# A change to a kernel

A Trainium2 kernel in Tile for eight cores. Each change is traced through the code before it is run; then its result is given, and at the end why.

## The inputs

From the reference program:

~~~python
kernel_name = 'mk_macaron_d2_jaxref_r8_83d8ac'
~~~

The reference program's inputs, by name, type and shape, before any split over the cores:

~~~text
L0_attn_x: bfloat16 [16, 512, 128]
L0_attn_Wq: bfloat16 [128, 128]
L0_attn_bq: bfloat16 [128]
L0_attn_Wk: bfloat16 [128, 128]
L0_attn_bk: bfloat16 [128]
L0_attn_Wv: bfloat16 [128, 128]
L0_attn_bv: bfloat16 [128]
L0_attn_Wo: bfloat16 [128, 128]
L0_attn_bo: bfloat16 [128]
L0_ffn_router_w: bfloat16 [128, 8]
L0_ffn_w1: bfloat16 [8, 128, 256]
L0_ffn_w3: bfloat16 [8, 128, 256]
L0_ffn_w2: bfloat16 [8, 256, 128]
L1_attn_ln_w: bfloat16 [128]
L1_attn_ln_b: bfloat16 [128]
L1_attn_W_qkv: bfloat16 [128, 384]
L1_attn_b_qkv: bfloat16 [384]
L1_attn_W_proj: bfloat16 [128, 128]
L1_attn_b_proj: bfloat16 [128]
L1_ffn_Wg: bfloat16 [128, 8]
L1_ffn_bg: bfloat16 [8]
L1_ffn_W1: bfloat16 [8, 128, 512]
L1_ffn_b1: bfloat16 [8, 512]
L1_ffn_W2: bfloat16 [8, 512, 128]
L1_ffn_b2: bfloat16 [8, 128]
~~~

## The kernel

This version passes the check below.

~~~python
import concourse.bass as bass
import concourse.tile as tile
from concourse import mybir
BF = mybir.dt.bfloat16
HF = mybir.dt.float16
F32 = mybir.dt.float32
AF = mybir.ActivationFunctionType
OP = mybir.AluOpType
AX = mybir.AxisListType
P = 128
NB = 2
NT = 4
T = 512
E = 8
EPS = 1e-5
SCALE = 1.0 / (8.0 ** 0.5)
SHIFT1 = 30.0
def input_shard_spec():
    return {"L0_attn_x": (("core_a", "core_b", "hbm"), None, None)}
class Pipeline:
    def __init__(self):
        self.now = 0
        self.items = []
        self.bg = []
    def at(self, delay, fn):
        self.items.append((self.now + delay, delay, len(self.items), fn))
    def tick(self, steps=1):
        due = sorted((i for i in self.items if i[0] <= self.now), key=lambda i: i[:3])
        self.items = [i for i in self.items if i[0] > self.now]
        for i in due:
            i[3]()
        for _ in range(steps):
            self.step()
        self.now += 1
    def step(self):
        while self.bg:
            ready, gen = self.bg[0]
            if not ready():
                return
            if next(gen, self) is not self:
                return
            self.bg.pop(0)
    def drain_bg(self):
        while self.bg:
            if not self.bg[0][0]():
                self.tick(0)
            self.step()
    def flush(self):
        while self.items:
            self.tick(0)
def kernel(tc, ins, outs):
    nc = tc.nc
    V, S, G, PE, SY = nc.vector, nc.scalar, nc.gpsimd, nc.tensor, nc.sync
    ET = mybir.EngineType
    from contextlib import ExitStack
    ctx = ExitStack()
    with ctx:
        cp = ctx.enter_context(tc.sbuf_pool(name="consts", bufs=1))
        wk = ctx.enter_context(tc.sbuf_pool(name="work", bufs=3))
        sm = ctx.enter_context(tc.sbuf_pool(name="small", bufs=4))
        pp = ctx.enter_context(tc.sbuf_pool(name="probs", bufs=4))
        pmm = ctx.enter_context(tc.psum_pool(name="mm", bufs=1))
        py = ctx.enter_context(tc.psum_pool(name="y", bufs=2))
        pm = ctx.enter_context(tc.psum_pool(name="misc", bufs=2))
        xb = cp.tile([P, NB * NT, P], BF, name="xb")
        rw = cp.tile([P, E], BF, name="rw")
        w1 = cp.tile([P, E, 256], BF, name="w1")
        w3 = cp.tile([P, E, 256], BF, name="w3")
        w2 = cp.tile([P, E, 2, P], BF, name="w2")
        def ldx(b):
            SY.dma_start(out=xb[:, b * NT:(b + 1) * NT, :],
                         in_=ins["L0_attn_x"][b].rearrange("(p t) h -> p t h", t=NT))
        ldx(0)
        SY.dma_start(out=rw[:], in_=ins["L0_ffn_router_w"][:, :])
        for (a, z) in ((0, 2), (2, 8)):
            SY.dma_start(out=w1[:, a:z], in_=ins["L0_ffn_w1"][a:z].rearrange("e h f -> h e f"))
            SY.dma_start(out=w3[:, a:z], in_=ins["L0_ffn_w3"][a:z].rearrange("e h f -> h e f"))
            SY.dma_start(out=w2[:, a:z], in_=ins["L0_ffn_w2"][a:z].rearrange("e (f c) h -> f e c h", f=P))
            if a == 0:
                ldx(1)
        wraw = cp.tile([P, 4, P], BF, name="wraw")
        bcols = cp.tile([P, 6], BF, name="bcols")
        wqkv1 = cp.tile([P, 3 * P], BF, name="wqkv1")
        wproj1 = cp.tile([P, P], BF, name="wproj1")
        bob = cp.tile([P, 2, P], BF, name="bob")
        b2 = cp.tile([P, P], BF, name="b2")
        wgx = cp.tile([P, E], BF, name="wgx")
        wgb = cp.tile([P, E], BF, name="wgb")
        W1x = cp.tile([P, E, 512], BF, name="W1x")
        W1b = cp.tile([P, E, 512], BF, name="W1b")
        W2 = cp.tile([P, E, 4, P], BF, name="W2")
        for i, n in enumerate(("Wq", "Wk", "Wv", "Wo")):
            SY.dma_start(out=wraw[:, i, :], in_=ins["L0_attn_" + n][:, :])
        colsrc = [ins["L0_attn_bq"], ins["L0_attn_bv"],
                  ins["L1_attn_b_qkv"][0:128], ins["L1_attn_b_qkv"][256:384],
                  ins["L1_attn_ln_w"], ins["L1_attn_ln_b"]]
        with nc.allow_non_contiguous_dma(reason="bias columns"):
            for i, s_ in enumerate(colsrc):
                SY.dma_start(out=bcols[:, i:i + 1], in_=s_.rearrange("(p o) -> p o", o=1))
        SY.dma_start(out=bob[:, 0, :], in_=ins["L0_attn_bo"][:].partition_broadcast(P))
        SY.dma_start(out=bob[:, 1, :], in_=ins["L1_attn_b_proj"][:].partition_broadcast(P))
        SY.dma_start(out=wqkv1[:], in_=ins["L1_attn_W_qkv"][:, :])
        SY.dma_start(out=wproj1[:], in_=ins["L1_attn_W_proj"][:, :])
        S.preload_act_table_set("silu_and_others")
        mhalf = cp.tile([P, 8], F32, name="mhalf")
        G.memset(mhalf[:], -0.5)
        ident = cp.tile([P, P], BF, name="ident")
        G.memset(ident[:], 0.0)
        G.affine_select(out=ident[:], in_=ident[:], compare_op=OP.not_equal, fill=1.0, base=0,
                        pattern=[[-1, P]], channel_multiplier=1)
        identh = cp.tile([P, P], HF, name="identh")
        sel = cp.tile([P, E, P], BF, name="sel")
        cTb = [cp.tile([P, T], HF, name="cTb%d" % i) for i in range(4)]
        ncT = [0]
        V.memset(sel[:], 0.0)
        for t_ in cTb[0:2]:
            V.memset(t_[:], 0.0)
        V.tensor_copy(identh[:], ident[:])
        onesz = cp.tile([P, 160], HF, name="onesz")
        vzb = [cp.tile([P, NT * 4, 160], HF, name="vzb%d" % i) for i in range(NB)]
        wgh = cp.tile([P, E], HF, name="wgh")
        W1 = cp.tile([P, E, 512], HF, name="W1")
        cnt = [0]
        def bank():
            i = cnt[0]
            cnt[0] += 1
            return pmm.tile([P, T], F32, name="mb%d" % (i % 4), tag="mb%d" % (i % 4), offset=2048 * (i % 4))[:]
        def pair():
            cnt[0] += cnt[0] % 2
            i = cnt[0]
            cnt[0] += 2
            i = i // 2 % 2
            return pmm.tile([P, 2, T], F32, name="mp%d" % i, tag="mp%d" % i, offset=4096 * i)
        def mm1(out, lhsT, rhs, start=True, stop=True, **kw):
            PE.matmul(out, lhsT, rhs, start=start, stop=stop, **kw)
        pl = Pipeline()
        def stats(src, res):
            st = sm.tile([P, NT, 6], F32, name="st")
            mv = sm.tile([P, NT, 2], F32, name="mv")
            ve = sm.tile([P, NT], F32, name="ve")
            rstd = sm.tile([P, NT], F32, name="rstd")
            for t in range(NT):
                V.bn_stats(st[:, t, :], src[:, t, :])
            yield
            for t in range(NT):
                V.bn_aggr(mv[:, t, :], st[:, t, :])
            V.tensor_scalar(ve[:], mv[:, :, 1], EPS, None, OP.add)
            G.tensor_tensor(rstd[:], ve[:], mhalf[:, 0:NT], OP.pow)
            yield
            yield
            res += [mv, rstd]
        def normT(src, mv, rs, res, natural=False, const=False, act=False):
            xn = wk.tile([P, NT, P], HF, name="xn")
            tp = pm.tile([P, NT, P], HF, name="tp", tag="misc")
            xT = wk.tile([P, T], HF, name="xT", bufs=4)
            for t in range(NT):
                V.tensor_scalar(xn[:, t, :], src[:, t, :], mv[:, t, 0:1], rs[:, t:t + 1], OP.subtract, OP.mult)
            if const:
                V.memset(xn[:, :, P - 1:P], 1.0)
            yield
            for t in range(NT):
                PE.transpose(tp[:, t, :], xn[:, t, :], identh[:])
            yield
            o, i = (xT[:].rearrange("h (p t) -> h t p", t=NT), tp[:]) if natural else \
                (xT[:], tp[:].rearrange("p t q -> p (t q)"))
            if act:
                S.activation(o, i, AF.Copy)
            else:
                V.tensor_copy(o, i)
            yield
            res.append(xT)
        def route(xT, wr, eps, res):
            lp = pm.tile([P, NT, E], F32, name="lp", tag="misc")
            for t in range(NT):
                mm1(lp[:, t, :], xT[:, t * P:(t + 1) * P], wr[:])
            yield
            l = sm.tile([P, NT, E], F32, name="l")
            V.tensor_copy(l[:], lp[:])
            m8 = sm.tile([P, NT, E], F32, name="m8")
            for t in range(NT):
                V.max(m8[:, t, :], l[:, t, :])
            d = sm.tile([P, NT, E], F32, name="d")
            V.tensor_tensor(d[:], l[:], m8[:, :, 0:1].to_broadcast([P, NT, E]), OP.subtract)
            th = sm.tile([P, NT, E], F32, name="th")
            msk = sm.tile([P, NT, E], F32, name="msk")
            V.tensor_tensor(msk[:], l[:], m8[:, :, 1:2].to_broadcast([P, NT, E]), OP.is_ge)
            yield
            S.activation(th[:], d[:], AF.Tanh, scale=0.5)
            yield
            den = sm.tile([P, NT, E], F32, name="den")
            V.tensor_scalar(den[:], th[:], -1.0, 1.0, OP.mult, OP.add)
            V.reciprocal(den[:], den[:])
            ex = sm.tile([P, NT, E], F32, name="ex")
            V.scalar_tensor_tensor(ex[:], th[:], 1.0, den[:], OP.add, OP.mult)
            em = sm.tile([P, NT, E], F32, name="em")
            V.tensor_tensor(em[:], ex[:], msk[:], OP.mult)
            s2 = sm.tile([P, NT], F32, name="s2")
            V.tensor_reduce(s2[:], em[:], AX.X, OP.add)
            if eps:
                s8 = sm.tile([P, NT], F32, name="s8")
                V.tensor_reduce(s8[:], ex[:], AX.X, OP.add)
                V.scalar_tensor_tensor(s2[:], s8[:], eps, s2[:], OP.mult, OP.add)
            r2 = sm.tile([P, NT], F32, name="r2")
            V.reciprocal(r2[:], s2[:])
            comb = sm.tile([P, NT, E], F32, name="comb")
            V.scalar_tensor_tensor(comb[:], em[:], 0.5, r2[:].unsqueeze(2).to_broadcast([P, NT, E]), OP.mult, OP.mult)
            cb = sm.tile([P, NT, E], HF, name="cb")
            V.tensor_copy(cb[:], comb[:])
            yield
            ctp = pm.tile([E, NT, P], HF, name="ctp", tag="misc")
            for t in range(NT):
                PE.transpose(ctp[:, t, :], cb[:, t, :], identh[:])
            yield
            cT = cTb[ncT[0] % 4]
            ncT[0] += 1
            V.tensor_copy(cT[0:E, :], ctp[:].rearrange("p t q -> p (t q)"))
            yield
            res += [comb, cT]
        def gate(xT, cT, e, direct):
            bc = pm.tile([P, T], F32, name="bc", tag="misc")
            mm1(bc[:], sel[:, e, :], cT[:])
            xw = wk.tile([P, T], HF, name="xw", bufs=7)
            if direct:
                V.tensor_tensor(xw[:], bc[:], xT[:], OP.mult)
            else:
                cbc = wk.tile([P, T], HF, name="cbc")
                S.activation(cbc[:], bc[:], AF.Copy)
                G.tensor_tensor(xw[:], cbc[:], xT[:], OP.mult)
            return xw
        def ffn0_pre(xin, res, act=False):
            r = []
            yield from stats(xin, r)
            yield from normT(xin, r[0], r[1], r, act=act)
            xT = r[2]
            yield from route(xT, rw, 0.0, r)
            res += [xT, r[4], {e: gate(xT, r[4], e, True) for e in range(2)}]
            yield
        def ffn0(xin, xout, pre, done):
            xT, cT, xw = pre
            y = py.tile([P, NT, P], F32, name="y", tag="y")
            for e in range(E):
                for fc in range(2):
                    g = bank()
                    mm1(g, w1[:, e].rearrange("h (f c) -> h c f", c=2)[:, fc, :], xT[:])
                    sg = wk.tile([P, T], HF, name="sg", bufs=4)
                    S.activation(sg[:], g, AF.Silu)
                    ne = 2 + fc if e == 0 else e + 3
                    if (e == 0 or fc == 0) and ne < E:
                        xw[ne] = gate(xT, cT, ne, False)
                    def up(e=e, fc=fc, sg=sg):
                        u = bank()
                        mm1(u, w3[:, e].rearrange("h (f c) -> h c f", c=2)[:, fc, :], xw[e][:])
                        h = wk.tile([P, T], HF, name="h", bufs=5)
                        V.tensor_tensor(h[:], u, sg[:], OP.mult)
                        def down():
                            for t in range(NT):
                                mm1(y[:, t, :], h[:, t * P:(t + 1) * P], w2[:, e, fc, :],
                                    start=(e == 0 and fc == 0 and t == 0), stop=(e == E - 1 and fc == 1),
                                    skip_group_check=True)
                            if e == E - 1 and fc == 1:
                                V.tensor_tensor(xout[:], y[:], xin[:], OP.add)
                                done()
                        pl.at(2, down)
                    pl.at(1, up)
                    yield
        def ffn1_pre(x, res):
            r = []
            yield from stats(x, r)
            yield from normT(x, r[0], r[1], r, const=True)
            yield from route(r[2], wgh, 1e-8, r)
            yb = pm.tile([P, NT, P], F32, name="yb", tag="misc")
            for t in range(NT):
                mm1(yb[:, t, :], r[4][:, t * P:(t + 1) * P], b2[:])
            yield
            V.tensor_tensor(x[:], yb[:], x[:], OP.add)
            res += [r[2], r[3]]
        def ffn1(x, pre, done, out_bf=None):
            xT, comb = pre
            for e in range(E):
                ys = []
                for fh in range(2):
                    g = pair()
                    for c in range(2):
                        mm1(g[:, c, :], W1[:, e].rearrange("h (f c) -> h c f", c=4)[:, fh * 2 + c, :], xT[:])
                    h = wk.tile([P, 2, T], HF, name="h1", bufs=4)
                    S.activation(h[:], g[:], AF.Gelu_apprx_tanh)
                    def down(e=e, fh=fh, h=h, ys=ys):
                        if fh == 0:
                            ys.append(py.tile([P, NT, P], F32, name="y1", tag="y"))
                        y = ys[0]
                        for t in range(NT):
                            for c in range(2):
                                mm1(y[:, t, :], h[:, c, t * P:(t + 1) * P], W2[:, e, fh * 2 + c, :],
                                    start=fh == 0 and t == 0 and c == 0, stop=fh == 1 and c == 1,
                                    skip_group_check=True)
                        if fh == 1:
                            dst = x if (out_bf is None or e < E - 1) else out_bf
                            for t in range(NT):
                                V.scalar_tensor_tensor(dst[:, t, :], y[:, t, :], comb[:, t, e:e + 1], x[:, t, :],
                                                       OP.mult, OP.add)
                            if e == E - 1:
                                done()
                    pl.at(2, down)
                    yield
        def qkv(zT, wq, wk_, wv, L, b, res):
            QT = wk.tile([P, 8, T], HF, name="QT", bufs=2)
            KT = wk.tile([P, T], HF, name="KT", bufs=2)
            qa = wk.tile([P, T], HF, name="qa", bufs=2)
            p = pm.tile([P, T], F32, name="qp", tag="misc")
            mm1(p[:], wq[:], zT[:])
            yield
            V.tensor_scalar(qa[:], p[:], bt[:, 2 * L:2 * L + 1], None, OP.add)
            p = pm.tile([P, T], F32, name="kp", tag="misc")
            mm1(p[:], wk_[:], zT[:])
            for s in range(4):
                V.tensor_scalar(QT[:, s, :], qa[:], ms[:, s:s + 1], None, OP.mult)
            yield
            V.tensor_copy(KT[:], p[:])
            for s in range(4, 8):
                V.tensor_scalar(QT[:, s, :], qa[:], ms[:, s:s + 1], None, OP.mult)
            vp = pm.tile([P, NT, P], F32, name="vp", tag="misc")
            for t in range(NT):
                mm1(vp[:, t, :], zT[:, t * P:(t + 1) * P], wv)
            yield
            Vz = vzb[b]
            V.tensor_copy(Vz[:].rearrange("p t (s w) -> p (t s) w", w=40)[:, :, 0:8],
                          vp[:].rearrange("p t (h d) -> p (t h) d", d=8))
            res += [QT, KT, Vz]
        def av(acc, lhs, s, kt, rhs, cols, first, last):
            for j in range(4):
                mm1(acc[32 * j:32 * j + 32, cols], lhs(kt * 4 + j, s), rhs(j), start=first, stop=last,
                    skip_group_check=True)
        def ones_l(kj, s):
            return onesz[:, 32 * s:32 * s + 32]
        def proj(O, Z, wo, x, done, natural=False):
            r = wk.tile([P, T], F32, name="r", bufs=2)
            o = wk.tile([P, T], F32, name="o", bufs=2)
            oT = wk.tile([P, T], HF, name="oT", bufs=2)
            V.tensor_copy(r[:], Z[:])
            V.tensor_copy(o[:], O[:])
            def norm(c):
                V.reciprocal(r[:, c], r[:, c])
                V.tensor_tensor(oT[:, c], o[:, c], r[:, c], OP.mult)
            for i in range(4):
                pl.at(i + 1, lambda i=i: norm(slice(i * P, i * P + P)))
            def fin():
                y = pm.tile([P, NT, P], F32, name="yo", tag="misc")
                for t in range(NT):
                    l = oT[:].rearrange("c (p t) -> c t p", t=NT)[:, t, :] if natural else oT[:, t * P:(t + 1) * P]
                    mm1(y[:, t, :], l, wo)
                V.tensor_tensor(x[:], y[:], x[:], OP.add)
                done()
            pl.at(6, fin)
        def attn0_pre(x, b, res, act=False):
            r = []
            yield from stats(x, r)
            yield from normT(x, r[0], r[1], r, natural=True, act=act)
            yield from qkv(r[2], wq0, wk0, wv0[:], 0, b, res)
            G.tensor_tensor(x[:], x[:], bout[:, 0:1, :].to_broadcast([P, NT, P]), OP.add)
        def attn0(x, pre, done):
            QT, KT, Vz = pre
            O = py.tile([P, T], F32, name="O", tag="y")
            Z = py.tile([P, T], F32, name="Z", tag="y")
            for s in range(4):
                for kp in range(2):
                    Pb = pp.tile([P, 4, 2, 160], BF, name="p0", tag="p0")
                    ws = (160, 160 if kp == 0 else 128)
                    for jj in range(2):
                        g = pair()
                        for kk in range(2):
                            kt = kp * 2 + kk
                            for c in range(2):
                                r = slice(64 * c, 64 * c + 64)
                                mm1(g[:, c, kk * 160:kk * 160 + ws[kk]], KT[r, kt * P:(kt + 1) * P],
                                    QT[r, 4 * jj + s, kt * P:kt * P + ws[kk]])
                        w_ = sum(ws)
                        S.activation(Pb[:, jj::2].rearrange("p j k q -> p j (k q)")[:, :, 0:w_],
                                     g[:, :, 0:w_], AF.Exp, scale=SCALE)
                        eng = V
                        if kp == 0:
                            d = Pb[:, jj::2]
                            eng.tensor_tensor(d, d, mask[:].unsqueeze(1).unsqueeze(1).to_broadcast([P, 2, 2, 160]),
                                              OP.mult)
                        else:
                            for kk in range(2):
                                d = Pb[:, jj::2, kk, 0:ws[kk]]
                                eng.tensor_tensor(d, d, mask[:, 0:ws[kk]].unsqueeze(1).to_broadcast([P, 2, ws[kk]]),
                                                  OP.mult)
                        if jj == 1:
                            def unit(s=s, kp=kp, Pb=Pb, ws=ws):
                                for acc, lhs in ((O, lambda kj, s: Vz[:, kj, 32 * s:32 * s + 32]), (Z, ones_l)):
                                    for kk in range(2):
                                        kt = kp * 2 + kk
                                        av(acc, lhs, s, kt, lambda j: Pb[:, j, kk, 0:ws[kk]],
                                           slice(kt * P, kt * P + ws[kk]), s == 0 and kt == 0, s == 3 and kt == 3)
                                if s == 3 and kp == 1:
                                    proj(O, Z, wo0[:], x, done, natural=True)
                            pl.at(3, unit)
                        yield
        def attn1_pre(x, b, res):
            r = []
            yield from stats(x, r)
            mv, rs = r
            vz = sm.tile([P, NT], F32, name="vz")
            V.tensor_tensor(vz[:], rs[:], rs[:], OP.mult)
            V.tensor_tensor(vz[:], vz[:], mv[:, :, 1], OP.mult)
            V.tensor_scalar(vz[:], vz[:], EPS, None, OP.add)
            rs2 = sm.tile([P, NT], F32, name="rs2")
            G.tensor_tensor(rs2[:], vz[:], mhalf[:, 0:NT], OP.pow)
            yield
            yield
            r12 = sm.tile([P, NT], F32, name="r12")
            V.tensor_tensor(r12[:], rs2[:], rs[:], OP.mult)
            yield from normT(x, mv, r12, r)
            for t in range(NT):
                z = wk.tile([P, P], F32, name="z")
                V.tensor_scalar(z[:], x[:, t, :], mv[:, t, 0:1], rs[:, t:t + 1], OP.subtract, OP.mult)
                G.tensor_tensor(z[:], z[:], bout[:, 1, :], OP.add)
                G.tensor_tensor(x[:, t, :], x[:, t, :], z[:], OP.add)
            yield from qkv(r[2], wq1, wk1, wv1[:], 1, b, res)
        def attn1(x, pre, done):
            QT, KT, Vz = pre
            O = py.tile([P, T], F32, name="O", tag="y")
            Z = py.tile([P, T], F32, name="Z", tag="y")
            for s in range(4):
                for kt in range(NT):
                    Pb = pp.tile([P, 4, T], BF, name="p1", tag="p1")
                    for jj in range(2):
                        g = pair()
                        for c in range(2):
                            r = slice(64 * c, 64 * c + 64)
                            mm1(g[:, c, :], KT[r, kt * P:(kt + 1) * P], QT[r, 4 * jj + s, :])
                        S.activation(Pb[:, jj::2, :], g[:], AF.Exp, bias=-SHIFT1, scale=SCALE)
                        if jj == 1:
                            def unit(s=s, kt=kt, Pb=Pb):
                                for acc, lhs in ((O, lambda kj, s: Vz[:, kj, 32 * s:32 * s + 32]), (Z, ones_l)):
                                    av(acc, lhs, s, kt, lambda j: Pb[:, j, :], slice(0, T),
                                       s == 0 and kt == 0, s == 3 and kt == NT - 1)
                                if s == 3 and kt == NT - 1:
                                    proj(O, Z, wproj1[:], x, done)
                            pl.at(2, unit)
                        yield
        wq0 = cp.tile([P, P], BF, name="wq0")
        wk0 = cp.tile([P, P], BF, name="wk0")
        wq1 = cp.tile([P, P], HF, name="wq1")
        wk1 = cp.tile([P, P], HF, name="wk1")
        wv0 = cp.tile([P, P], BF, name="wv0")
        wo0 = cp.tile([P, P], BF, name="wo0")
        wv1 = cp.tile([P, P], HF, name="wv1")
        bc32 = cp.tile([P, 6], F32, name="bc32")
        bt = cp.tile([P, 4], F32, name="bt")
        btb = cp.tile([P, 4], BF, name="btb")
        bout = cp.tile([P, 2, P], F32, name="bout")
        ms = cp.tile([P, 8], F32, name="ms")
        mask = cp.tile([P, 160], BF, name="mask")
        def load_late():
            SY.dma_start(out=wgx[0:P - 1, :], in_=ins["L1_ffn_Wg"][0:P - 1, :])
            SY.dma_start(out=wgx[P - 1:P, :], in_=ins["L1_ffn_bg"][:].rearrange("(o e) -> o e", o=1))
            SY.dma_start(out=wgb[0:P - 1, :], in_=ins["L1_ffn_Wg"][P - 1, :].partition_broadcast(P - 1))
            SY.dma_start(out=b2[0:E, :], in_=ins["L1_ffn_b2"][:, :])
            SY.dma_start(out=W1x[0:P - 1], in_=ins["L1_ffn_W1"][:, 0:P - 1, :].rearrange("e h f -> h e f"))
            SY.dma_start(out=W1x[P - 1:P], in_=ins["L1_ffn_b1"][:, :].rearrange("(o e) f -> o e f", o=1))
            SY.dma_start(out=W1b[0:P - 1], in_=ins["L1_ffn_W1"][:, P - 1, :].partition_broadcast(P - 1))
            SY.dma_start(out=W2[:], in_=ins["L1_ffn_W2"][:].rearrange("e (f c) h -> f e c h", f=P))
        def fill():
            G.memset(onesz[:], 0.0)
            G.memset(onesz[:].rearrange("p (s w) -> p s w", w=40)[:, :, 0:8], 1.0)
            G.memset(wgb[96:P, :], 0.0)
            G.memset(b2[:], 0.0)
            G.memset(vzb[0][:], 0.0)
            G.memset(mask[:], 1.0)
            G.affine_select(out=mask[:], in_=mask[:], compare_op=OP.is_ge, fill=0.0, base=0,
                            pattern=[[1, 160]], channel_multiplier=-1)
            G.affine_select(out=mask[:], in_=mask[:], compare_op=OP.is_ge, fill=0.0, base=31,
                            pattern=[[-1, 160]], channel_multiplier=1)
        def prep():
            V.tensor_reduce(ms[:], ident[:].rearrange("p (j s d) -> p s j d", s=8, d=8), AX.XY, OP.add)
            tpw = pm.tile([P, 4, P], BF, name="tpw", tag="misc")
            for i in range(4):
                PE.transpose(tpw[:, i, :], wraw[:, i, :], ident[:])
            yield
            for i, dst in ((0, wq0), (1, wk0), (2, wv0), (3, wo0)):
                S.activation(dst[:], tpw[:, i, :], AF.Copy)
            V.tensor_copy(bc32[:], bcols[:])
            lb = pm.tile([P, 2], F32, name="lb", tag="misc")
            for i in range(2):
                mm1(lb[:, i:i + 1], wqkv1[:, 2 * i * P:(2 * i + 1) * P], bcols[:, 5:6])
            yield
            V.tensor_tensor(bt[:, 2:4], lb[:], bc32[:, 2:4], OP.add)
            V.tensor_copy(bt[:, 0:2], bc32[:, 0:2])
            V.tensor_copy(btb[:], bt[:])
            for i, dst in ((0, wq1), (1, wk1), (2, wv1)):
                V.tensor_scalar(dst[:], wqkv1[:, i * P:(i + 1) * P], bc32[:, 4:5], None, OP.mult)
            yield
            po = pm.tile([P, 2, P], F32, name="po", tag="misc")
            mm1(po[:, 0, :], btb[:, 1:2].to_broadcast([P, P]), wo0[:])
            mm1(po[:, 1, :], btb[:, 3:4].to_broadcast([P, P]), wproj1[:])
            yield
            V.tensor_tensor(bout[:], po[:], bob[:], OP.add)
            yield
        def prep_late():
            G.memset(vzb[1][:], 0.0)
            yield
            for t_ in cTb[2:4]:
                G.memset(t_[:], 0.0)
            G.memset(W1b[96:P], 0.0)
            load_late()
            yield
            G.tensor_tensor(wgh[:], wgx[:], wgb[:], OP.subtract)
            yield
            for e in range(E):
                G.tensor_tensor(W1[:, e], W1x[:, e], W1b[:, e], OP.subtract)
                yield
        xs = [cp.tile([P, NT, P], F32, name="xs%d" % b) for b in range(NB)]
        ob = cp.tile([P, NB, NT, P], BF, name="ob")
        every = [cp.tile([P, 8, NT * P], BF, name="every%d" % b) for b in range(NB)]
        out = outs[0]
        def send(b):
            with tc.collective(replica_groups=[list(range(8))], shared_outs=[every[b][:]], sems=1) as cc:
                (recv,) = cc.sems
                cc.remote_dma_broadcast_einops(every[b][:], ob[:, b].rearrange("p t h -> p (t h)"), remote_sem=recv,
                                               repeat="R p f -> S p R f")
                cc.wait_inc(recv, 16, acquire=[every[b][:]])
            for r in range(0, 8, 2):
                SY.dma_start(out=out[:].rearrange("(r b) (p t) h -> b p r t h", b=NB, t=NT)[b, :, r:r + 2],
                             in_=every[b][:, r:r + 2, :].rearrange("p r (t h) -> p r t h", t=NT))
        xin = [xb[:, b * NT:(b + 1) * NT, :] for b in range(NB)]
        stages = [
            (lambda b, r, a: ffn0_pre(xin[b], r, act=a), lambda b, p, d: ffn0(xin[b], xs[b], p, d)),
            (lambda b, r, a: attn0_pre(xs[b], b, r, act=a), lambda b, p, d: attn0(xs[b], p, d)),
            (lambda b, r, a: ffn0_pre(xs[b], r, act=a), lambda b, p, d: ffn0(xs[b], xs[b], p, d)),
            (lambda b, r, a: ffn1_pre(xs[b], r), lambda b, p, d: ffn1(xs[b], p, d)),
            (lambda b, r, a: attn1_pre(xs[b], b, r), lambda b, p, d: attn1(xs[b], p, d)),
            (lambda b, r, a: ffn1_pre(xs[b], r), lambda b, p, d: ffn1(xs[b], p, d, ob[:, b])),
        ]
        K = len(stages)
        finished = {(b, -1) for b in range(NB)}
        def add_bg(b, k, act):
            pre[b, k] = []
            pl.bg.append((lambda: (b, k - 1) in finished, stages[k][0](b, pre[b, k], act)))
        with tc.manual_schedule(engines={ET.PE, ET.Activation, ET.DVE, ET.Pool}):
            pre = {}
            G.affine_select(out=sel[:], in_=sel[:], compare_op=OP.not_equal, fill=1.0, base=0,
                            pattern=[[-1, E], [0, P]], channel_multiplier=1)
            add_bg(0, 0, False)
            pl.drain_bg()
            fill()
            for k in range(K):
                for b in range(NB):
                    nb, nk = (1, k) if b == 0 else (0, k + 1)
                    if nk < K:
                        add_bg(nb, nk, k in (0, 2))
                    if k == 0 and b == 0:
                        pl.bg.append((lambda: True, prep()))
                    if k == 0 and b == 1:
                        pl.bg.append((lambda: True, prep_late()))
                    def done(b=b, k=k):
                        finished.add((b, k))
                        if k == K - 1:
                            send(b)
                    for _ in stages[k][1](b, pre[b, k], done):
                        pl.tick()
                    pl.drain_bg()
            pl.flush()
~~~

## The check

Each version is built for the chip and then run in the instruction-level simulator with its race detector on. The run must end, and the outputs must be finite and agree with the reference within bounds. A version can fail by a data race, a semaphore race, a deadlock, NaN or inf, wrong values, a read of memory that it has not written, or a refusal by the build. The simulator fills memory that was never written with NaN and refuses most reads of bytes that still belong to an earlier tile. Tile gives a tile its slot at its first write; tiles of one tag take their slots in the order in which the code first writes them, while other ready work may be reordered; a deadlock over slots is found when the kernel is built.

## Change 1, to the kernel above

~~~diff
--- before.py
+++ after.py
@@ -22,6 +22,7 @@
         self.now = 0
         self.items = []
         self.bg = []
+        self.lazy = None
     def at(self, delay, fn):
         self.items.append((self.now + delay, delay, len(self.items), fn))
     def tick(self, steps=1):
@@ -31,6 +32,8 @@
             i[3]()
         for _ in range(steps):
             self.step()
+        if self.lazy is not None and self.now % 4 == 0 and next(self.lazy, self) is self:
+            self.lazy = None
         self.now += 1
     def step(self):
         while self.bg:
@@ -153,8 +156,15 @@
             xn = wk.tile([P, NT, P], HF, name="xn")
             tp = pm.tile([P, NT, P], HF, name="tp", tag="misc")
             xT = wk.tile([P, T], HF, name="xT", bufs=4)
-            for t in range(NT):
-                V.tensor_scalar(xn[:, t, :], src[:, t, :], mv[:, t, 0:1], rs[:, t:t + 1], OP.subtract, OP.mult)
+            if act:
+                nb = sm.tile([P, NT], F32, name="nb")
+                V.scalar_tensor_tensor(nb[:], mv[:, :, 0], -1.0, rs[:], OP.mult, OP.mult)
+                yield
+                for t in range(NT):
+                    S.activation(xn[:, t, :], src[:, t, :], AF.Identity, bias=nb[:, t:t + 1], scale=rs[:, t:t + 1])
+            else:
+                for t in range(NT):
+                    V.tensor_scalar(xn[:, t, :], src[:, t, :], mv[:, t, 0:1], rs[:, t:t + 1], OP.subtract, OP.mult)
             if const:
                 V.memset(xn[:, :, P - 1:P], 1.0)
             yield
@@ -302,7 +312,7 @@
                                 done()
                     pl.at(2, down)
                     yield
-        def qkv(zT, wq, wk_, wv, L, b, res):
+        def qkv(zT, wq, wk_, wv, L, b, res, act=False):
             QT = wk.tile([P, 8, T], HF, name="QT", bufs=2)
             KT = wk.tile([P, T], HF, name="KT", bufs=2)
             qa = wk.tile([P, T], HF, name="qa", bufs=2)
@@ -313,18 +323,25 @@
             p = pm.tile([P, T], F32, name="kp", tag="misc")
             mm1(p[:], wk_[:], zT[:])
             for s in range(4):
-                V.tensor_scalar(QT[:, s, :], qa[:], ms[:, s:s + 1], None, OP.mult)
-            yield
-            V.tensor_copy(KT[:], p[:])
-            for s in range(4, 8):
-                V.tensor_scalar(QT[:, s, :], qa[:], ms[:, s:s + 1], None, OP.mult)
+                V.tensor_scalar(QT[:, s, :], qa[:], ms[:, 8 + s:9 + s] if L == 0 else ms[:, s:s + 1], None, OP.mult)
+            yield
+            if act:
+                S.activation(KT[:], p[:], AF.Copy)
+            else:
+                V.tensor_copy(KT[:], p[:])
+            if L == 1:
+                for s in range(4, 8):
+                    V.tensor_scalar(QT[:, s, :], qa[:], ms[:, s:s + 1], None, OP.mult)
             vp = pm.tile([P, NT, P], F32, name="vp", tag="misc")
             for t in range(NT):
                 mm1(vp[:, t, :], zT[:, t * P:(t + 1) * P], wv)
             yield
             Vz = vzb[b]
-            V.tensor_copy(Vz[:].rearrange("p t (s w) -> p (t s) w", w=40)[:, :, 0:8],
-                          vp[:].rearrange("p t (h d) -> p (t h) d", d=8))
+            vo, vi = Vz[:].rearrange("p t (s w) -> p (t s) w", w=40)[:, :, 0:8], vp[:].rearrange("p t (h d) -> p (t h) d", d=8)
+            if act:
+                S.activation(vo, vi, AF.Copy)
+            else:
+                V.tensor_copy(vo, vi)
             res += [QT, KT, Vz]
         def av(acc, lhs, s, kt, rhs, cols, first, last):
             for j in range(4):
@@ -332,12 +349,15 @@
                     skip_group_check=True)
         def ones_l(kj, s):
             return onesz[:, 32 * s:32 * s + 32]
-        def proj(O, Z, wo, x, done, natural=False):
+        def proj(O, Z, wo, x, done, natural=False, act=False):
             r = wk.tile([P, T], F32, name="r", bufs=2)
             o = wk.tile([P, T], F32, name="o", bufs=2)
             oT = wk.tile([P, T], HF, name="oT", bufs=2)
+            if act:
+                S.activation(o[:], O[:], AF.Copy)
+            else:
+                V.tensor_copy(o[:], O[:])
             V.tensor_copy(r[:], Z[:])
-            V.tensor_copy(o[:], O[:])
             def norm(c):
                 V.reciprocal(r[:, c], r[:, c])
                 V.tensor_tensor(oT[:, c], o[:, c], r[:, c], OP.mult)
@@ -355,7 +375,7 @@
             r = []
             yield from stats(x, r)
             yield from normT(x, r[0], r[1], r, natural=True, act=act)
-            yield from qkv(r[2], wq0, wk0, wv0[:], 0, b, res)
+            yield from qkv(r[2], wq0, wk0, wv0[:], 0, b, res, act)
             G.tensor_tensor(x[:], x[:], bout[:, 0:1, :].to_broadcast([P, NT, P]), OP.add)
         def attn0(x, pre, done):
             QT, KT, Vz = pre
@@ -370,13 +390,13 @@
                         for kk in range(2):
                             kt = kp * 2 + kk
                             for c in range(2):
-                                r = slice(64 * c, 64 * c + 64)
+                                r = slice(64 * c + 32 * jj, 64 * c + 32 * jj + 32)
                                 mm1(g[:, c, kk * 160:kk * 160 + ws[kk]], KT[r, kt * P:(kt + 1) * P],
-                                    QT[r, 4 * jj + s, kt * P:kt * P + ws[kk]])
+                                    QT[r, s, kt * P:kt * P + ws[kk]])
                         w_ = sum(ws)
                         S.activation(Pb[:, jj::2].rearrange("p j k q -> p j (k q)")[:, :, 0:w_],
                                      g[:, :, 0:w_], AF.Exp, scale=SCALE)
-                        eng = V
+                        eng = G if jj == 0 and s % 2 == 0 else V
                         if kp == 0:
                             d = Pb[:, jj::2]
                             eng.tensor_tensor(d, d, mask[:].unsqueeze(1).unsqueeze(1).to_broadcast([P, 2, 2, 160]),
@@ -394,7 +414,7 @@
                                         av(acc, lhs, s, kt, lambda j: Pb[:, j, kk, 0:ws[kk]],
                                            slice(kt * P, kt * P + ws[kk]), s == 0 and kt == 0, s == 3 and kt == 3)
                                 if s == 3 and kp == 1:
-                                    proj(O, Z, wo0[:], x, done, natural=True)
+                                    proj(O, Z, wo0[:], x, done, natural=True, act=True)
                             pl.at(3, unit)
                         yield
         def attn1_pre(x, b, res):
@@ -451,7 +471,7 @@
         bt = cp.tile([P, 4], F32, name="bt")
         btb = cp.tile([P, 4], BF, name="btb")
         bout = cp.tile([P, 2, P], F32, name="bout")
-        ms = cp.tile([P, 8], F32, name="ms")
+        ms = cp.tile([P, 12], F32, name="ms")
         mask = cp.tile([P, 160], BF, name="mask")
         def load_late():
             SY.dma_start(out=wgx[0:P - 1, :], in_=ins["L1_ffn_Wg"][0:P - 1, :])
@@ -461,6 +481,9 @@
             SY.dma_start(out=W1x[0:P - 1], in_=ins["L1_ffn_W1"][:, 0:P - 1, :].rearrange("e h f -> h e f"))
             SY.dma_start(out=W1x[P - 1:P], in_=ins["L1_ffn_b1"][:, :].rearrange("(o e) f -> o e f", o=1))
             SY.dma_start(out=W1b[0:P - 1], in_=ins["L1_ffn_W1"][:, P - 1, :].partition_broadcast(P - 1))
+            for a in range(0, E, 2):
+                SY.dma_start(out=W1b[P - 1:P, a:a + 2, :].rearrange("o a f -> o (a f)"),
+                             in_=sel[64:65].rearrange("o e p -> o (e p)"))
             SY.dma_start(out=W2[:], in_=ins["L1_ffn_W2"][:].rearrange("e (f c) h -> f e c h", f=P))
         def fill():
             G.memset(onesz[:], 0.0)
@@ -474,7 +497,8 @@
             G.affine_select(out=mask[:], in_=mask[:], compare_op=OP.is_ge, fill=0.0, base=31,
                             pattern=[[-1, 160]], channel_multiplier=1)
         def prep():
-            V.tensor_reduce(ms[:], ident[:].rearrange("p (j s d) -> p s j d", s=8, d=8), AX.XY, OP.add)
+            V.tensor_reduce(ms[:, 0:8], ident[:].rearrange("p (j s d) -> p s j d", s=8, d=8), AX.XY, OP.add)
+            V.tensor_tensor(ms[:, 8:12], ms[:, 0:4], ms[:, 4:8], OP.add)
             tpw = pm.tile([P, 4, P], BF, name="tpw", tag="misc")
             for i in range(4):
                 PE.transpose(tpw[:, i, :], wraw[:, i, :], ident[:])
@@ -503,8 +527,6 @@
             yield
             for t_ in cTb[2:4]:
                 G.memset(t_[:], 0.0)
-            G.memset(W1b[96:P], 0.0)
-            load_late()
             yield
             G.tensor_tensor(wgh[:], wgx[:], wgb[:], OP.subtract)
             yield
@@ -545,20 +567,24 @@
             add_bg(0, 0, False)
             pl.drain_bg()
             fill()
+            load_late()
             for k in range(K):
                 for b in range(NB):
                     nb, nk = (1, k) if b == 0 else (0, k + 1)
                     if nk < K:
-                        add_bg(nb, nk, k in (0, 2))
+                        add_bg(nb, nk, k in (0, 1, 2))
                     if k == 0 and b == 0:
                         pl.bg.append((lambda: True, prep()))
                     if k == 0 and b == 1:
-                        pl.bg.append((lambda: True, prep_late()))
+                        pl.lazy = prep_late()
                     def done(b=b, k=k):
                         finished.add((b, k))
                         if k == K - 1:
                             send(b)
                     for _ in stages[k][1](b, pre[b, k], done):
-                        pl.tick()
+                        pl.tick(2 if k in (3, 5) else 1)
+                    if (k, b) == (2, 1):
+                        while pl.lazy is not None:
+                            pl.tick(0)
                     pl.drain_bg()
             pl.flush()
~~~

### Trace

1. The hunks in order.
- `Pipeline`: adds `lazy`, a generator stepped once per tick when `now % 4 == 0`.
- `normT`: with `act`, a new `nb` tile ([P,4] F32, pool `small`), one more yield, and four `S.activation(... AF.Identity, bias=nb, scale=rs)` into `xn`.
- `qkv`: gains `act`. For L == 0 only `QT[:, 0:4]` is written, with masks `ms[:, 8+s]`. The KT and Vz copies can go to ScalarE.
- `proj`: O is evacuated by ScalarE for attn0.
- `attn0`: the QK contraction shrinks from 64 rows to 32, `QT[r, s]` is read, and the mask multiply goes to GpSimd when jj == 0 and s is even.
- `ms`: grows to 12 columns, and `prep` fills 8:12.
- `load_late`: four DMAs from `sel[64:65]` into `W1b[127]`. `prep_late` loses the W1b memset and the call of `load_late`, which now follows `fill()`.
- Driver: act for k in (0,1,2), prep_late as lazy, two background steps per tick in k 3 and 5, and a lazy drain after (2,1).

2. Head selection. `ms[p,s]` sums ident over j and d, so it is 1 where (p//8) % 8 == s. `ms[:, 8:12]` adds columns s and s+4, giving 1 where (p//8) % 4 == s. Before, rows 64c..64c+63 with mask 4jj+s kept head 8c+4jj+s. Now rows 64c+32jj..+31 hold heads 8c+4jj to 8c+4jj+3, and mask s keeps 8c+4jj+s. First trip c=0, jj=0, s=0: head 0. Middle trip c=0, jj=1, s=2: head 6. Last trip c=1, jj=1, s=3: rows 96..127, head 15. The same heads are chosen, so `Pb[:, jj::2]` keeps its meaning.

3. Are QT planes 4..7 read unwritten? attn0 reads `QT[r, s, ...]` with s in 0..3, all written for L == 0. attn1 reads `4 * jj + s`, and the `if L == 1:` block still writes 4..7. `ms[:, 8:12]` is written in `prep`, which is queued during (0,0) and drained before `attn0_pre(0)` is added.

4. Row tiles. With K = 32 the operands start at partitions 0, 32, 64 or 96, and KT and QT share `r`. The Trainium skill's TensorE page lists those starts as the legal tile rows. Its PSUM page warns that two row tiles must not write one bank at once. For jj=0, c=0 uses row tile 0 into the bank of `g[:, 0]`, and c=1 uses row tile 64 into the bank of `g[:, 1]`. kk=1 repeats the same row tile in the same bank. For jj=1, row tiles 32 and 96 go to the pair that `pair()` gives next, which is the other `mp` pair unless a pending `up` calls `bank()` in between. A pair comes back only after its Exp has read it. No bank takes two row tiles without a reader between them.
Each bank also gets two `start=True` matmuls on disjoint columns, 0:160 and 160:320. The second clears bits, not data, and nothing accumulates later.

5. ScalarE normalization: x·rstd + (−mean·rstd). `nb` is `(mean * -1.0) * rs`, as required, in fp32. `rs` is `rstd`, an F32 [P,4] tile, so `scale=rs[:, t:t + 1]` is a [P,1] pointer, which the skill's ScalarE page allows for both scale and bias. The name `nb` is local to `normT` and does not touch the driver's `nb`. `xn` is fully written for t = 0..3 before the transposes. `const` is used only by ffn1_pre, which passes no act. Later `G.tensor_tensor(x[:], ...)` overwrites a source read by ScalarE; Tile tracks that dependency.

6. ScalarE copies. The KT copy reads `kp` before `vp` is written. `vo` and `vi` are both [P,64,8]. In `proj`, O and Z are separate `y` tiles, so ScalarE reads one bank while VectorE reads another. All are PSUM to SBUF, legal for ScalarE.

7. Does GpSimd masking touch PSUM? `Pb` and `mask` are SBUF tiles. With kp=0, d is [P,2,2,160] against a doubly broadcast mask; with kp=1, [P,2,160] then [P,2,128]. The 128:160 tail of the last kk is written by neither Exp nor mask, and `unit` reads `0:ws[kk]`, so it is unread. `mask` is finished in `fill()`.

8. W1b row 127. The removed memset gave zeros there. `sel` is zeroed, and the affine_select sets 1 only where partition equals e, e in 0..7, so partition 64 is all zero. The sizes are 8·128 = 1024 elements against 2·512 = 1024 per DMA; a = 0, 2, 4, 6 covers all eight experts. The other DMA writes rows 0..126, so the two are disjoint. `sel` is written before `load_late()` is traced and never afterwards.
`wgb[96:P]` and `b2` are memset in `fill()`, traced before their DMAs; wgb row 127 keeps its zeros.

9. Lazy order. The steps are vzb[1], cTb[2:4], wgh, W1[0..7], end: 12 in all. Stage (0,1) has 16 ticks, so four steps, including vzb[1] and both cTb. `attn0_pre(1)` starts no earlier than (1,0), after the vzb[1] memset. cTb[2] is first used by `ffn0_pre(0)` at k=2, added in (1,1). The 16 ticks of each of (1,0) and (1,1) give eight more steps, so W1 is done before k=3; the `while pl.lazy is not None` loop would finish it anyway, since `now` advances.

10. Could slots of tag misc deadlock? A background tile lives across a yield, and gate's `bc` and fin's `yo` are consumed in the trace as soon as they are made, so two slots serve one live tile plus one transient. The extra yield in `normT` comes before the first write of `tp`, and lazy takes no PSUM. `tick(2)` only shortens lifetimes. Pool's wait for W1x and W1b is on DMAs that depend on earlier Pool work only, so there is no cycle.

11. Space: `nb` takes 4 small slots and `ms` 32 bytes more; growth is slight.

12. Weighing: no fault was found. The riskiest new access is the 32-row contraction, with row tiles up to partition 96. It is closed by `r = slice(64 * c + 32 * jj, ...)` together with `g[:, c, ...]`, which gives the two row tiles of one pair a bank each, and by the Exp that reads a pair before it comes back. The residual risk is a builder rule about partition 96 or operand forms that the printed lines do not show. The forecast is a pass.

Verdict before the run: it passes the check (chance of passing: 84 in 100).

### Result

The version passed the check.

## Why change 1 passed

A near version was refused by the build:

~~~text
ValueError: I-288: neuron-cc cannot compile the DMA traced at kernel.py:555. Its destination access pattern on W1b_138 is [[1024, 4], [1, 1024]] ([step, count] in elements, after Bass reshaped it to match the other side), starting at element 520192. Dim 0 has a step of 1024, but dim 0 on SB visits partitions, which are 4096 elements apart in this tensor. To stay inside one partition, make that partition dim 0 with a count of 1 and put the steps in later dims, for example tile[p : p + 1, :].rearrange("o (a b) -> o a b", b=...). To visit several partitions, step a multiple of 4096 elements, or issue one DMA for each step of dim 0.
~~~

From that version to this one:

~~~diff
--- before.py
+++ after.py
@@ -482,6 +482,7 @@
             SY.dma_start(out=W1x[P - 1:P], in_=ins["L1_ffn_b1"][:, :].rearrange("(o e) f -> o e f", o=1))
             SY.dma_start(out=W1b[0:P - 1], in_=ins["L1_ffn_W1"][:, P - 1, :].partition_broadcast(P - 1))
-            SY.dma_start(out=W1b[P - 1:P].rearrange("o (a c) f -> (o a) (c f)", a=4),
-                         in_=sel[64:68].rearrange("a e p -> a (e p)"))
+            for a in range(0, E, 2):
+                SY.dma_start(out=W1b[P - 1:P, a:a + 2, :].rearrange("o a f -> o (a f)"),
+                             in_=sel[64:65].rearrange("o e p -> o (e p)"))
             SY.dma_start(out=W2[:], in_=ins["L1_ffn_W2"][:].rearrange("e (f c) h -> f e c h", f=P))
         def fill():
~~~

The easiest place to break was the replacement for the removed W1b memset: zeros for row 127 of W1b, now brought by DMA from `sel[64:65]`. The line that keeps it right is `W1b[P - 1:P, a:a + 2, :].rearrange("o a f -> o (a f)")`. Dim 0 stays the single partition 127 and the 1024 elements run along it; a = 0, 2, 4, 6 covers all eight experts. The source row is zero, because `sel` holds a 1 only on partitions 0 to 7.

The near version wrote `W1b[P - 1:P].rearrange("o (a c) f -> (o a) (c f)", a=4)`. That folds a into dim 0, and the message reports `[[1024, 4], [1, 1024]]` starting at 520192, which is 127 × 4096. Dim 0 steps 1024 elements, while partitions of this tensor lie 4096 apart, so the build refused it.

The rule comes from the message: on the SBUF side of a DMA, dim 0 visits partitions, so steps inside one partition may not stand there; to visit several partitions, the message says to step a multiple of the row. The Trainium skill's DMA page likewise takes the partition from dim 0 only. The mis-addressing it describes is for partition steps in later dims, so it does not contradict the refusal. How the near version would run on a chip is not run.

The trace in hindsight. Step 8 decided it, but only in part: it proved the zeros, the sizes and the disjoint rows, and never tested whether dim 0 of the destination stays one partition.

Step 4 is false at "disjoint columns, 0:160 and 160:320": for kp=1 `ws` is (160, 128), so the second range is 160:288. They remain disjoint.

Step 10 is false at "depend on earlier Pool work only": the W1b row DMAs read `sel`, which `V.memset(sel[:], 0.0)` also writes. That memset is traced earlier too, so no cycle follows.

The pass settles step 12's doubt about operands at partition 96 for this build and the simulator, not for the chip.

To carry over. When a DMA fills part of one SBUF partition, check that the rearranged destination keeps that partition alone in dim 0 with count 1; folding a free axis into dim 0 gives a step smaller than the row, which the build refuses.
